# Rebalancing the rotary-embedding multiplies and the low-half query split between the Pool and Vector engines in the attention projection

A Trainium2 kernel in raw Bass, reviewed for correctness before it was run.

## The reference

~~~python
import numpy as np
import jax
import jax.numpy as jnp
def _softmax(x, axis=-1):
    return jax.nn.softmax(x, axis=axis)
def _gelu(x):
    return jax.nn.gelu(x, approximate=True)
def _silu(x):
    return jax.nn.silu(x)
def _sigmoid(x):
    return jax.nn.sigmoid(x)
def _layernorm(x, axis=-1, eps=1e-05):
    m = jnp.mean(x, axis=axis, keepdims=True)
    v = jnp.var(x, axis=axis, keepdims=True)
    return (x - m) / jnp.sqrt(v + eps)
def _scatter_add(tgt, idx, src, axis=0):
    return tgt.at[idx].add(src)
def _segment_sum(src, seg, n):
    return jax.ops.segment_sum(src, seg, n)
kernel_name = 'mk_seq_postln_d1_jaxref_r4_f3922a'
def setup_inputs(seed: int=0):
    np.random.seed(seed)
    _w = jnp.asarray
    def _L0_attn_setup():
        import jax, jax.numpy as jnp
        import numpy as np
        B, SEQ, EMBED, HEADS = (1, 1024, 1024, 16)
        HEAD_DIM = EMBED // HEADS
        ROT = 64
        MASKED_BIAS = -1000000000.0
        def _rotate_every_two(x):
            x1 = x[..., ::2]
            x2 = x[..., 1::2]
            return jnp.stack((-x2, x1), axis=-1).reshape(x.shape)
        def _apply_rope(x, sin, cos):
            sin = jnp.repeat(sin, 2, axis=-1)[None, :, None, :]
            cos = jnp.repeat(cos, 2, axis=-1)[None, :, None, :]
            return x * cos + _rotate_every_two(x) * sin
        key = jax.random.key(seed)
        ks = jax.random.split(key, 5)
        s = 0.02
        return {'hidden_states': jax.random.normal(ks[0], (B, SEQ, EMBED), jnp.float32), 'w_q': jax.random.normal(ks[1], (EMBED, EMBED), jnp.float32) * s, 'w_k': jax.random.normal(ks[2], (EMBED, EMBED), jnp.float32) * s, 'w_v': jax.random.normal(ks[3], (EMBED, EMBED), jnp.float32) * s, 'w_out': jax.random.normal(ks[4], (EMBED, EMBED), jnp.float32) * s}
    _L0_attn_in = _L0_attn_setup()
    def _L0_ffn_setup():
        import jax, jax.numpy as jnp
        import numpy as np
        key = jax.random.key(seed)
        k1, k2, k3 = jax.random.split(key, 3)
        B, S, D_in, D_out = (4, 512, 1024, 1024)
        x = jax.random.normal(k1, (B, S, D_in), dtype=jnp.float32)
        weight = jax.random.randint(k2, (D_out, D_in), -32, 32, dtype=jnp.int32).astype(jnp.int8)
        scales = (jax.random.uniform(k3, (D_out,), dtype=jnp.float32) * 0.002 + 0.0005).astype(jnp.float16)
        return {'x': x, 'weight': weight, 'scales': scales}
    _L0_ffn_in = _L0_ffn_setup()
    _d = {'L0_attn_hidden_states': _L0_attn_in['hidden_states'], 'L0_attn_w_q': _L0_attn_in['w_q'], 'L0_attn_w_k': _L0_attn_in['w_k'], 'L0_attn_w_v': _L0_attn_in['w_v'], 'L0_attn_w_out': _L0_attn_in['w_out'], 'L0_ffn_weight': _L0_ffn_in['weight'], 'L0_ffn_scales': _L0_ffn_in['scales']}
    _x0 = _d['L0_attn_hidden_states']
    _d['L0_attn_hidden_states'] = jax.random.normal(jax.random.fold_in(jax.random.key(seed), 1), (4, 512, 1024), dtype=_x0.dtype)
    del _x0
    return _d
def reference(L0_attn_hidden_states, L0_attn_w_q, L0_attn_w_k, L0_attn_w_v, L0_attn_w_out, L0_ffn_weight, L0_ffn_scales):
    def _L0_attn_ref(hidden_states, w_q, w_k, w_v, w_out):
        import jax, jax.numpy as jnp
        import numpy as np
        B, SEQ, EMBED, HEADS = (1, 1024, 1024, 16)
        HEAD_DIM = EMBED // HEADS
        ROT = 64
        MASKED_BIAS = -1000000000.0
        def _rotate_every_two(x):
            x1 = x[..., ::2]
            x2 = x[..., 1::2]
            return jnp.stack((-x2, x1), axis=-1).reshape(x.shape)
        def _apply_rope(x, sin, cos):
            sin = jnp.repeat(sin, 2, axis=-1)[None, :, None, :]
            cos = jnp.repeat(cos, 2, axis=-1)[None, :, None, :]
            return x * cos + _rotate_every_two(x) * sin
        Bt, S, E = hidden_states.shape
        q = (hidden_states @ w_q.T).reshape(Bt, S, HEADS, HEAD_DIM)
        k = (hidden_states @ w_k.T).reshape(Bt, S, HEADS, HEAD_DIM)
        v = (hidden_states @ w_v.T).reshape(Bt, S, HEADS, HEAD_DIM)
        inv_freq = 1.0 / 10000.0 ** (jnp.arange(0, ROT, 2, dtype=jnp.float32) / ROT)
        sinusoid = jnp.arange(S, dtype=jnp.float32)[:, None] * inv_freq[None, :]
        sin, cos = (jnp.sin(sinusoid), jnp.cos(sinusoid))
        q = jnp.concatenate([_apply_rope(q[..., :ROT], sin, cos), q[..., ROT:]], axis=-1)
        k = jnp.concatenate([_apply_rope(k[..., :ROT], sin, cos), k[..., ROT:]], axis=-1)
        q = q.transpose(0, 2, 1, 3).astype(jnp.float32)
        k = k.transpose(0, 2, 1, 3).astype(jnp.float32)
        v = v.transpose(0, 2, 1, 3)
        scores = jnp.einsum('bhqd,bhkd->bhqk', q, k)
        causal = jnp.tril(jnp.ones((S, S), dtype=bool))[None, None]
        scores = jnp.where(causal, scores, MASKED_BIAS)
        scores = scores / jnp.sqrt(jnp.float32(HEAD_DIM))
        attn = jax.nn.softmax(scores, axis=-1).astype(v.dtype)
        out = jnp.einsum('bhqk,bhkd->bhqd', attn, v)
        out = out.transpose(0, 2, 1, 3).reshape(Bt, S, E)
        return out @ w_out.T
    def _L0_ffn_ref(x, weight, scales):
        import jax, jax.numpy as jnp
        import numpy as np
        w_dequant = weight.astype(jnp.float32) * scales.astype(jnp.float32)[:, None]
        return jnp.einsum('bsi,oi->bso', x, w_dequant)
    x = L0_attn_hidden_states
    x = _layernorm(x + _L0_attn_ref(x, L0_attn_w_q, L0_attn_w_k, L0_attn_w_v, L0_attn_w_out), axis=-1)
    x = _layernorm(x + _L0_ffn_ref(x, L0_ffn_weight, L0_ffn_scales), axis=-1)
    return x
_drawn_inputs = setup_inputs
def setup_inputs(seed=0):
    import zlib
    import numpy as np
    out = dict(_drawn_inputs(seed))
    spreads = {}
    factors = {}
    for name, (base, spread) in spreads.items():
        noise = np.random.default_rng([zlib.crc32(name.encode()), seed]).standard_normal(out[name].shape)
        drawn = base * np.exp(spread * noise) if base else spread * noise
        out[name] = jnp.asarray(drawn.astype(out[name].dtype))
    for name, factor in factors.items():
        out[name] = (out[name] * factor).astype(out[name].dtype)
    return out
~~~

## The kernel before

This version failed with a data race:

~~~text
RaceCondition: Serialization hazard (Pool instruction with Q7 core 4 reading SBUF partitions 64-79 then Pool instruction with Q7 core 0 reading SBUF partitions 64-79): the earlier instruction is Pool instruction #23 and engine Pool is only synchronized with Pool instructions through #19 when the current instruction issues; two Q7 cores both reading, or both writing, the same 16 SBUF partitions at the same time can corrupt data and hang the Pool engine (seen on trn2 hardware). Make the Pool engine wait for the earlier instruction's completion before it issues the current one.
Earlier instruction:
I-746 :  PL TensorTensor wait:S[w_hi_ready]>=8 out=[dt.float32r@w_lo1_set:[[1024, 128], [1, 1024]]] in=[dt.float32@w_raw1_set:[[1024, 128], [1, 1024]], dt.float32@w_hi1_set:[[1024, 128], [1, 1024]]] op=AluOpType.subtract  update:S[w_ready]++1
Current instruction:
I-750 :  PL TensorTensor wait:S[qk_hi_ready]>=3 out=[dt.float32r@q_st_set+263680:[[4096, 64], [1, 512]]] in=[dt.float32@qk_raw0_set+32768:[[512, 64], [1, 512]], dt.float32@q_st_set+263168:[[4096, 64], [1, 512]]] op=AluOpType.subtract  update:S[q_lo_ready]++1
~~~

Parts that the change does not touch are left out, as marked.

~~~python
from contextlib import ExitStack
import concourse.bass as bass
from concourse import mybir
F32 = mybir.dt.float32
F32R = mybir.dt.float32r
F16 = mybir.dt.float16
I8 = mybir.dt.int8
I32 = mybir.dt.int32
ACT = mybir.ActivationFunctionType
ALU = mybir.AluOpType
P = 128
BATCHES, SEQ, EMBED = 4, 512, 1024
HEADS, HEAD_DIM = 16, 64
GROUPS = 4
GROUP_HEADS = HEADS // GROUPS
TOK_TILES = SEQ // P
E_TILES = EMBED // P
TASKS = TOK_TILES * GROUP_HEADS
UNIT = 1024
G_UNITS, WO_UNITS, W8_UNITS, X_UNITS = 6, 8, 8, 4
HALF = EMBED // 2
SCALE = float(HEAD_DIM) ** -0.5
MASKED = -1.0e30
EPS = 1e-05
QKU, VU = 4, 2
ROUNDS = 2 * (4 + 2)
PAIRS = TASKS // 2
UNITS = TASKS // 4
STEPS = TASKS + 4
def layer_program(nc, x_units, x_rows, w_units, w8_units, scales, cos_table, sin_table, out):
    ctx = ExitStack()
    with ctx:
        def sb(name, shape, dt=F32):
            return ctx.enter_context(nc.sbuf_tensor(name, shape, dt))
        def pb(name):
            return ctx.enter_context(nc.psum_tensor(name, [P, 512], F32))
        def sem(name):
            return ctx.enter_context(nc.semaphore(name))
# ... lines 39 to 46 left out
        y = [sb(f"y{t}", [P, EMBED]) for t in range(TOK_TILES)]
        k_st = sb("k_st", [P, GROUP_HEADS, SEQ], F32R)
        q_st = sb("q_st", [P, GROUP_HEADS, 2, SEQ], F32R)
        qk_raw = [sb(f"qk_raw{u}", [P, SEQ]) for u in range(QKU)]
        w8_words = [raw[:, :].bitcast(I32) for raw in qk_raw]
        w8 = [words.bitcast(I8).rearrange("p (u c) -> p u c", u=2) for words in w8_words]
        qk_swap = [sb(f"qk_swap{i}", [P, SEQ]) for i in range(2)]
        cos_sb = sb("cos_sb", [P, SEQ])
        sin_sb = sb("sin_sb", [P, SEQ])
        v_sb = sb("v_sb", [P, TOK_TILES, GROUP_HEADS, 2 * HEAD_DIM], F32R)
        prob = [sb(f"prob{i}", [P, SEQ]) for i in range(3)]
        pt_hi = [sb(f"pt_hi{i}", [P, TOK_TILES, 2 * P], F32R) for i in range(2)]
# ... lines 59 to 83 left out
        stored = [sem(f"stored{t}") for t in range(TOK_TILES)]
        swapped = [sem(f"swapped{i}") for i in range(2)]
        tables_loaded = sem("tables_loaded")
        w8_loaded = sem("w8_loaded")
        consts_ready = sem("consts_ready")
# ... lines 89 to 93 left out
        qk_evacuated = sem("qk_evacuated")
        sin_mul, cos_mul, roped = sem("sin_mul"), sem("cos_mul"), sem("roped")
        qk_hi_ready, q_ready, k_ready = sem("qk_hi_ready"), sem("q_ready"), sem("k_ready")
        q_lo_ready = sem("q_lo_ready")
        v_hi_ready, v_ready = sem("v_hi_ready"), sem("v_ready")
        s_done, max_done, exp_done = sem("s_done"), sem("max_done"), sem("exp_done")
# ... lines 100 to 112 left out
        def task(tau):
            i = TOK_TILES - 1 - 2 * (tau // PAIRS) - tau % 2
            return i, tau // 2 % GROUP_HEADS, P * (i + 1)
        def unit_tiles(w):
            return slice(2, 4) if w < UNITS // 2 else slice(0, 2)
        def v_parts(tiles, part):
            blocks = v_sb[:, tiles, :, :].rearrange("p t (a j) (c d) -> p (t a) (j c) d", j=2, c=2)
            return blocks[:, :, 0:4:3, :] if part == "hi" else blocks[:, :, 1:3, :]
        def head_rows(j):
            return slice(j * HEAD_DIM, (j + 1) * HEAD_DIM), slice(j * 2 * P, (j + 1) * 2 * P)
        def g_pos(m, tails):
# ... lines 124 to 126 left out
        G_SLOT = [0, 1, 0, 1, 2, 3]
        SPLIT_STEP = {2: 4, 3: 7, 4: 8, 5: 10}
        AHEAD_STEP = {0: 13, 1: 16}
        ROUND_STEP = [13, 14, 17, 18]
# ... lines 131 to 146 left out
        def _(sp):
# ... lines 148 to 158 left out
            def swap_qk(m, u):
                sp.wait_ge(qk_evacuated, m * QKU + (u + 1))
                for q in range(4):
                    sp.dma_start(qk_swap[u % 2][32 * q:32 * q + 32, :],
                                  qk_raw[u][32 * (q ^ 1):32 * (q ^ 1) + 32, :]).then_inc(swapped[u % 2], 16)
            def loads(g, m, tails, ahead):
                def unit(k):
# ... lines 166 to 182 left out
            def prologue():
# ... lines 184 to 189 left out
                load_x(0, 3)
                sp.dma_start(cos_sb[:, :], cos_table).then_inc(tables_loaded, 16)
                sp.dma_start(sin_sb[:, :], sin_table).then_inc(tables_loaded, 16)
                sp.dma_start(scale_raw, scales.partition_broadcast(P)).then_inc(tables_loaded, 16)
                loads(GROUPS - 1, 0, 0, "first")
                for t in range(TOK_TILES):
# ... lines 196 to 200 left out
                    for x in range(2):
                        load_x(b + 1, x)
                if fill:
                    loads(g, m, tails, ahead)
                if last_x:
                    for x in range(2, X_UNITS):
                        load_x(b + 1, x)
            def tail(b, groups):
                for w in range(2, WO_UNITS):
                    if w == 4:
                        sp.wait_ge(q_ready, groups * GROUP_HEADS)
                        sp.wait_ge(consts_ready, 1)
                        sp.wait_ge(k_ready, groups * GROUP_HEADS)
                        sp.wait_ge(consts_ready, 1)
                        for i in range(QKU):
                            sp.dma_start(w8_words[i], w8_units[i, :, :]).then_inc(w8_loaded, 16)
                    load_w(GROUPS * G_UNITS + w, wo_pos(groups, b) + w, w)
                if groups is not BATCHES * GROUPS:
                    for k in range(2):
                        load_w(k, wo_pos(groups, b) + WO_UNITS + k, k)
                for t in range(TOK_TILES):
                    sp.wait_ge(z_done, b * TOK_TILES + (t + 1))
                    sp.wait_ge(consts_ready, 1)
                    sp.dma_start(out[b * TOK_TILES + t, :, :], y[t][:, :]).then_inc(stored[t], 16)
                if groups is not BATCHES * GROUPS:
                    for t in range(TOK_TILES):
                        sp.wait_ge(stored[t], b * 16 + 16)
                        sp.wait_ge(consts_ready, 1)
                        load_rows(b + 1, t)
            program(body, tail, prologue, sp)
            for t in range(TOK_TILES):
                sp.wait_ge(stored[t], BATCHES * 16)
        @block.gpsimd
        def _(pool):
            def split_lo(pos, loads, unit, slot):
                pool.wait_ge(w_hi_ready, pos + 1)
                nc.gpsimd.tensor_tensor(w_lo[slot][:, :], w_raw[unit % 2][:, :], f32(w_hi[slot][:, :]),
                                        ALU.subtract).then_inc(w_ready, 1)
            def rotate_sin(m, u):
                pool.wait_ge(swapped[u % 2], (m * 2 + u // 2 + 1) * 64)
                if isinstance(m, int) and m == 0 and u == 0:
                    pool.wait_ge(tables_loaded, 48)
                nc.gpsimd.tensor_tensor(qk_swap[u % 2][:, :], qk_swap[u % 2][:, :], sin_sb[:, :],
                                        ALU.mult).then_inc(sin_mul, 1)
            def q_low(m, u):
                for j in range(2):
                    rows, head = head_rows(j)[0], u // 2 * 2 + j
                    pool.wait_ge(qk_hi_ready, m * ROUNDS + (ROUNDS // 2 * (u // 2) + 2 * j + 1))
                    nc.gpsimd.tensor_tensor(q_st[rows, head, 1, :], qk_raw[u][rows, :],
                                            f32(q_st[rows, head, 0, :]), ALU.subtract).then_inc(q_lo_ready, 1)
            def group(m, tails, ahead_m, ahead):
                for s in range(STEPS + 2):
                    for k, at in SPLIT_STEP.items():
                        if at == s and m is not None:
                            split_lo(g_pos(m, tails) + k, None, k, G_SLOT[k])
                    for k, at in AHEAD_STEP.items():
                        if at == s and ahead:
                            split_lo(g_pos(ahead_m, tails) + k, None, k, k)
                    if s >= 6 and s % 3 == 0 and (s - 6) // 3 < QKU and m is not None:
                        rotate_sin(m, (s - 6) // 3)
                    if m is not None and s in (17, 19):
                        q_low(m, s - 17)
            def prologue():
                nc.gpsimd.memset(mask[:, :], 0.0).then_inc(consts_step, 1)
                nc.gpsimd.memset(ident[:, :], 0.0).then_inc(consts_step, 1)
                nc.gpsimd.memset(minus_half[:, :], -0.5).then_inc(consts_step, 1)
                pool.wait_ge(consts_step, 3)
                nc.gpsimd.affine_select(out=mask[:, SEQ - P:SEQ], in_=mask[:, SEQ - P:SEQ],
                                        compare_op=ALU.is_ge, fill=MASKED, base=0, pattern=[[-1, P]],
                                        channel_multiplier=1).then_inc(consts_step, 1)
                nc.gpsimd.affine_select(out=ident[:, :], in_=ident[:, :], compare_op=ALU.not_equal, fill=1.0,
                                        base=0, pattern=[[-1, P]], channel_multiplier=1).then_inc(consts_step, 1)
                pool.wait_ge(consts_step, 5)
                nc.gpsimd.memset(turn[:, :], 0.0).then_inc(consts_ready, 1)
                for k in range(2):
                    split_lo(k, None, k, k)
                group(0, 0, 1, "group")
            def body(b, g, ahead, fill=True, new_x=False, last_x=False):
                n = b * GROUPS + g
                group(n + 1 if fill else None, b, n + 2, ahead)
            def tail(b, groups):
                for w in range(2, WO_UNITS):
                    split_lo(wo_pos(groups, b) + w, None, w, w % 4)
                def rsqrt(which, t):
                    pool.wait_ge(ve_done, b * 8 + (4 * which + t + 1))
                    nc.gpsimd.tensor_tensor(rstd[:, t:t + 1], var_eps[:, t:t + 1], minus_half[:, :],
                                            ALU.pow).then_inc(rstd_ready, 1)
                for t in range(TOK_TILES):
                    rsqrt(0, t)
                for t in range(TOK_TILES - 1):
                    rsqrt(1, t)
                if groups is not BATCHES * GROUPS:
                    for k in range(2):
                        pool.wait_ge(w8_free, b * 3 + (k + 1))
                        split_lo(wo_pos(groups, b) + WO_UNITS + k, None, k, k)
                rsqrt(1, TOK_TILES - 1)
            program(body, tail, prologue, pool)
        @block.scalar
        def _(act):
            def copy(dst, src):
# ... lines 301 to 306 left out
            def split_g(m, tails, k):
                if not (isinstance(m, int) and m == 0 and k in (0, 1, 4, 5)):
                    if k < 4:
                        act.wait_ge(qk_done, m * QKU + (k - 1))
                    else:
                        act.wait_ge(v_done, m * VU)
                split_hi(g_loads(m, tails, k), k, G_SLOT[k])
            def split_x(b, x):
                if not isinstance(b, int) or b > 0:
                    if x < X_UNITS - 1:
                        act.wait_ge(x_used, (b * GROUPS - 1) * 3 + (x + 1))
                    else:
                        act.wait_ge(v_done, b * GROUPS * VU)
                act.wait_ge(x_loaded[x % 2], (b * 2 + x // 2 + 1) * 16)
                copy(x_hi[:, 2 * x:2 * x + 2, :], x_raw[x % 2][:, :].rearrange("p (e s) -> p e s", e=2))\
                    .then_inc(x_hi_ready, 1)
            def evacuate_qk(m, u):
                act.wait_ge(qk_done, m * QKU + (u + 1))
                if u >= 2:
                    act.wait_ge(roped, m * QKU + (u - 1))
                elif not (isinstance(m, int) and m == 0):
                    act.wait_ge(q_ready, m * GROUP_HEADS)
                    act.wait_ge(k_ready, m * GROUP_HEADS)
                copy(qk_raw[u][:, :], u_ps[u % 2][:, :]).then_inc(qk_evacuated, 1)
            def qk_round(m, u):
                act.wait_ge(roped, m * QKU + (u + 1))
                if not (isinstance(m, int) and m == 0):
                    act.wait_ge(s_done, m * TASKS - (4 if u < 2 else 0))
                for j in range(2):
                    rows, head = head_rows(j)[0], u // 2 * 2 + j
                    if u % 2 == 0:
                        for to in (rows, head_rows(1 - j)[0]):
                            copy(q_st[to, head, 0, :], qk_raw[u][rows, :]).then_inc(qk_hi_ready, 1)
                    else:
                        copy(k_st[rows, head, :], qk_raw[u][rows, :]).then_inc(qk_hi_ready, 1)
            def v_round(m, v):
                act.wait_ge(v_done, m * VU + (v + 1))
                if not (isinstance(m, int) and m == 0):
                    act.wait_ge(pv_done, m * PAIRS + ((4 if v == 0 else 8) - PAIRS))
                tiles = slice(2, 4) if v == 0 else slice(0, 2)
                copy(v_parts(tiles, "hi"), u_ps[v][:, :].rearrange("p (a j d) -> p a j d", j=2, d=HEAD_DIM))\
                    .then_inc(v_hi_ready, 1)
# ... lines 349 to 361 left out
            def o_move(n, w):
                act.wait_ge(pv_done, n * PAIRS + (2 * w + 2))
                for j in range(2):
                    rows, cols = head_rows(j)
                    copy(o_part[rows, :], o_ps[w % 2][head_rows(1 - j)[0], cols]).then_inc(o_part_ready, 1)
            def ot_round(g, n, w):
                act.wait_ge(o_sum_done, n * UNITS * 2 + (2 * w + 2))
# ... lines 369 to 371 left out
            def group(n, b, g, m, tails, ahead_m, ahead, last_x):
                for s in range(STEPS + 2):
                    if m is not None and s % 3 == 0 and 1 <= s // 3 <= QKU:
                        evacuate_qk(m, s // 3 - 1)
                    if n is not None and 2 <= s < TASKS + 2:
# ... lines 377 to 386 left out
                    for k, at in AHEAD_STEP.items():
                        if at == s and ahead == "group":
                            split_g(ahead_m, tails, k)
                        if at == s and ahead == "wo":
                            act.wait_ge(qk_done, ahead_m * QKU + (k - 1))
                            split_hi(g_loads(ahead_m, tails, k), k, k)
                    if m is not None and s == 16:
                        v_round(m, 0)
                    if m is not None and s in ROUND_STEP:
                        qk_round(m, ROUND_STEP.index(s))
                    if last_x and s >= 17 and s - 17 < X_UNITS:
                        split_x(b + 1, s - 17)
                    if m is not None and s == STEPS:
                        v_round(m, 1)
            def prologue():
# ... lines 402 to 407 left out
                group(None, 0, 0, 0, 0, 1, "group", False)
                act.wait_ge(tables_loaded, 48)
                copy(scale_sb[:, :], scale_raw).then_inc(scale_ready, 1)
            def body(b, g, ahead, fill=True, new_x=False, last_x=False):
                n = b * GROUPS + g
                group(n, b, g, n + 1 if fill else None, b, n + 2, ahead, last_x)
            def tail(b, groups):
                for w in range(2, WO_UNITS):
                    if w < 4:
                        act.wait_ge(v_done, groups * VU)
                    elif w < 7:
                        act.wait_ge(wo_slot_free, b * 5 + (w - 3))
                    else:
                        act.wait_ge(op_done, b * 8 + 4)
                    split_hi(groups * (G_UNITS // 2) + b * (WO_UNITS // 2) + w // 2, w, w % 4)
                def int8_weights(f):
                    if f % 4 < 2:
                        act.wait_ge(wo_slot_free, b * 5 + (f % 4 + 4))
                    else:
                        act.wait_ge(op_done, b * 8 + 8)
                    act.wait_ge(w8_loaded, b * 64 + 64)
                    slot = w_hi[f] if f < 4 else w_lo[f - 4]
                    copy(slot[:, :], w8[f // 2][:, f % 2, :]).then_inc(w8_ready, 1)
                def x1t_round(t):
                    for k in range(2):
                        act.wait_ge(x1tt_done, b * 8 + (2 * t + k + 1))
                        copy(ot_hi[:, t, 4 * k:4 * k + 4, :], u_ps[k][:, :].rearrange("p (e q) -> p e q", e=4))\
                            .then_inc(x1t_hi_ready, 1)
                for f in W8_ORDER[:4]:
                    int8_weights(f)
                x1t_round(0)
                for f in W8_ORDER[4:]:
                    int8_weights(f)
                for t in range(1, TOK_TILES):
                    x1t_round(t)
                if groups is not BATCHES * GROUPS:
                    for k in range(2):
                        act.wait_ge(ffn_done, b * 8 + 7)
                        split_hi(groups * (G_UNITS // 2) + (b + 1) * (WO_UNITS // 2) + k // 2, k, k)
            program(body, tail, prologue, act)
        @block.vector
        def _(dve):
            def x_low(b, x):
                dve.wait_ge(x_hi_ready, b * X_UNITS + (x + 1))
                nc.vector.tensor_tensor(x_lo[:, 2 * x:2 * x + 2, :],
                                        x_raw[x % 2][:, :].rearrange("p (e s) -> p e s", e=2),
                                        f32(x_hi[:, 2 * x:2 * x + 2, :]), ALU.subtract).then_inc(x_ready, 1)
            def rotate_cos(m, u):
                dve.wait_ge(swapped[u % 2], (m * 2 + u // 2 + 1) * 64)
                if isinstance(m, int) and m == 0 and u == 0:
                    dve.wait_ge(tables_loaded, 48)
                nc.vector.tensor_tensor(qk_raw[u][:, :], qk_raw[u][:, :], cos_sb[:, :], ALU.mult)\
                    .then_inc(cos_mul, 1)
            def rotate_add(m, u):
                dve.wait_ge(sin_mul, m * QKU + (u + 1))
                dve.wait_ge(cos_mul, m * QKU + (u + 1))
                nc.vector.tensor_tensor(qk_raw[u][:, :], qk_raw[u][:, :], qk_swap[u % 2][:, :], ALU.add)\
                    .then_inc(roped, 1)
            def k_low(m, u):
                for j in range(2):
                    rows, other, head = head_rows(j)[0], head_rows(1 - j)[0], u // 2 * 2 + j
                    dve.wait_ge(qk_hi_ready, m * ROUNDS + (ROUNDS // 2 * (u // 2) + 4 + j + 1))
                    nc.vector.tensor_tensor(k_st[other, head, :], qk_raw[u][rows, :], f32(k_st[rows, head, :]),
                                            ALU.subtract).then_inc(k_ready, 1)
            def q_low_double(m, u):
                for j in range(2):
                    rows, other, head = head_rows(j)[0], head_rows(1 - j)[0], u + j
                    dve.wait_ge(q_lo_ready, m * GROUP_HEADS + (u + j + 1))
                    nc.vector.tensor_copy(q_st[other, head, 1, :], f32(q_st[rows, head, 1, :])).then_inc(q_ready, 1)
            def v_low(m, v):
                tiles = slice(2, 4) if v == 0 else slice(0, 2)
                dve.wait_ge(v_hi_ready, m * VU + (v + 1))
                nc.vector.tensor_tensor(v_parts(tiles, "lo"),
                                        u_ps[v][:, :].rearrange("p (a j d) -> p a j d", j=2, d=HEAD_DIM),
                                        f32(v_parts(tiles, "hi")), ALU.subtract).then_inc(v_ready, 1)
            def row_max(n, tau):
                w = task(tau)[2]
                dve.wait_ge(s_done, n * TASKS + (tau + 1))
                nc.vector.memset(turn[:, tau % 2:tau % 2 + 1], 0.0).then_inc(max_done, 1)
                dve.wait_ge(consts_ready, 1)
                nc.vector.tensor_tensor_reduce(out=prob[tau % 3][:, 0:w], in0=s_ps[tau % 2][:, 0:w],
                                               in1=mask[:, SEQ - w:SEQ], scale=-SCALE, scalar=3.0e38,
                                               op0=ALU.add, op1=ALU.min,
                                               accum_out=neg_max[:, tau % 2:tau % 2 + 1]).then_inc(max_done, 1)
            def normalise_p(n, tau):
                dve.wait_ge(exp_done, n * TASKS + (tau + 1))
                w, col = task(tau)[2], slice(tau % 2, tau % 2 + 1)
                nc.vector.reciprocal(row_rec[:, col], row_sum[:, col]).then_inc(rec_done, 1)
                dve.wait_ge(rec_done, n * TASKS + (tau + 1))
                nc.vector.tensor_scalar(prob[tau % 3][:, 0:w], prob[tau % 3][:, 0:w], row_rec[:, col], None,
                                        ALU.mult).then_inc(norm_done, 1)
            def pt_low(n, tau):
                i, p = task(tau)[0], tau // 2
                block = (slice(None), slice(0, i + 1), slice(i % 2 * P, i % 2 * P + P))
                dve.wait_ge(pt_hi_ready, n * TASKS + (tau + 1))
                nc.vector.tensor_tensor(pt_lo[p % 2][block],
                                        t_ps[tau % 2][:, 0:(i + 1) * P].rearrange("p (k q) -> p k q", q=P),
                                        f32(pt_hi[p % 2][block]), ALU.subtract).then_inc(pt_ready, 1)
            def o_add(n, w):
                if w >= 1:
                    dve.wait_ge(ot_ready, n * UNITS + w)
                dve.wait_ge(o_part_ready, n * UNITS * 2 + (2 * w + 2))
                for j in range(2):
                    rows, cols = head_rows(j)
                    nc.vector.tensor_tensor(o_sum[rows, :], o_ps[w % 2][rows, cols], o_part[rows, :], ALU.add)\
                        .then_inc(o_sum_done, 1)
            def ot_low(g, n, w):
                block = (slice(None), unit_tiles(w), bass.ds(g * 2 + w % 2, 1), slice(None))
                dve.wait_ge(ot_hi_ready, n * UNITS + (w + 1))
                dve.wait_ge(o_sum_done, n * UNITS * 2 + (2 * w + 2))
                nc.vector.tensor_tensor(ot_lo[block].rearrange("p t e q -> p t (e q)"),
                                        o_sum[:, :].rearrange("p (t q) -> p t q", q=P),
                                        f32(ot_hi[block].rearrange("p t e q -> p t (e q)")), ALU.subtract)\
                    .then_inc(ot_ready, 1)
            def group(n, b, g, m, last_x):
                for s in range(STEPS + 2):
                    if n is not None and s < TASKS:
                        row_max(n, s)
                    if n is not None and 1 <= s <= TASKS:
                        normalise_p(n, s - 1)
                    if n is not None and 2 <= s < TASKS + 2:
                        pt_low(n, s - 2)
                    if n is not None and s >= 8 and s % 4 == 0:
                        o_add(n, (s - 8) // 4)
                    if n is not None and s >= 9 and s % 4 == 1:
                        ot_low(g, n, (s - 9) // 4)
                    if m is not None and s >= 6 and s % 3 == 0 and (s - 6) // 3 < QKU:
                        rotate_cos(m, (s - 6) // 3)
                    if m is not None and s >= 7 and (s - 7) % 3 == 0 and (s - 7) // 3 < QKU:
                        rotate_add(m, (s - 7) // 3)
                    if m is not None and s == 16:
                        v_low(m, 0)
                    if m is not None and s - 1 in (ROUND_STEP[1], ROUND_STEP[3]):
                        k_low(m, ROUND_STEP.index(s - 1))
                    if m is not None and s in (19, 21):
                        q_low_double(m, s - 19)
                    if last_x and s >= 18 and s - 18 < X_UNITS:
                        x_low(b + 1, s - 18)
                    if m is not None and s == STEPS:
                        v_low(m, 1)
            def prologue():
                for x in range(X_UNITS):
                    x_low(0, x)
                group(None, 0, 0, 0, False)
            def body(b, g, ahead, fill=True, new_x=False, last_x=False):
                n = b * GROUPS + g
                group(n, b, g, n + 1 if fill else None, last_x)
            def tail(b, groups):
                def half_stats(t, h, seen):
                    nc.vector.bn_stats(stats[:, t, 6 * h:6 * h + 6], y[t][:, h * HALF:(h + 1) * HALF])\
                        .then_inc(stats_done, 1)
                def row_stats(which, t, stats_seen):
                    dve.wait_ge(stats_done, b * 16 + stats_seen)
                    nc.vector.memset(turn[:, 2 + t:3 + t], 0.0).then_inc(mv_done, 1)
                    nc.vector.bn_aggr(mean_var[:, t, :], stats[:, t, :]).then_inc(mv_done, 1)
                    dve.wait_ge(mv_done, b * 16 + 2 * (4 * which + t + 1))
                    nc.vector.tensor_scalar(var_eps[:, t:t + 1], mean_var[:, t, 1:2], EPS, None, ALU.add)\
                        .then_inc(ve_done, 1)
                def normalise(which, t, ready):
                    dve.wait_ge(rstd_ready, b * 8 + (4 * which + t + 1))
                    nc.vector.tensor_scalar(y[t][:, :], y[t][:, :], mean_var[:, t, 0:1], rstd[:, t:t + 1],
                                            ALU.subtract, ALU.mult).then_inc(ready, 1)
                def x1t_low(t):
                    for k in range(2):
                        dve.wait_ge(x1t_hi_ready, b * 8 + (2 * t + k + 1))
                        nc.vector.tensor_tensor(ot_lo[:, t, 4 * k:4 * k + 4, :],
                                                u_ps[k][:, :].rearrange("p (e q) -> p e q", e=4),
                                                f32(ot_hi[:, t, 4 * k:4 * k + 4, :]), ALU.subtract)\
                            .then_inc(x1t_ready, 1)
                for q in range(2 * TOK_TILES):
                    h, t = q // TOK_TILES, q % TOK_TILES
                    if h == 0:
                        dve.wait_ge(y_loaded[t], b * 16 + 16)
                    cols = slice(h * HALF, (h + 1) * HALF)
                    dve.wait_ge(op_done, b * 8 + (q + 1))
                    nc.vector.tensor_tensor(y[t][:, cols], op_ps[h][t][:, :], y[t][:, cols], ALU.add)\
                        .then_inc(op_added, 1)
                    dve.wait_ge(op_added, b * 8 + (q + 1))
                    half_stats(t, h, None)
                    if h == 1:
# ... lines 588 to 592 left out
                normalise(0, TOK_TILES - 1, x1_done)
                dve.wait_ge(scale_ready, 1)
                for t in range(TOK_TILES):
                    for h in range(2):
                        q = 2 * t + h + 1
                        cols = slice(h * HALF, (h + 1) * HALF)
                        dve.wait_ge(ffn_done, b * 8 + q)
                        nc.vector.tensor_tensor(z_mul_sb[h][:, :], t_ps[h][:, :], scale_sb[:, cols], ALU.mult)\
                            .then_inc(z_mul, 1)
                        dve.wait_ge(z_mul, b * 8 + q)
                        nc.vector.tensor_tensor(y[t][:, cols], z_mul_sb[h][:, :], y[t][:, cols], ALU.add)\
                            .then_inc(z_added, 1)
                        dve.wait_ge(z_added, b * 8 + q)
                        half_stats(t, h, None)
                        if h == 0 and t + 1 < TOK_TILES:
# ... lines 608 to 611 left out
                normalise(1, TOK_TILES - 1, z_done)
            program(body, tail, prologue, dve)
        @block.tensor
        def _(pe):
# ... lines 616 to 619 left out
            def project_qk(m, tails, u, e, new_x_batch):
                if e == 0:
                    pe.wait_ge(w_ready, g_pos(m, tails) + (u + 1))
                    if u >= 2:
                        pe.wait_ge(qk_evacuated, m * QKU + (u - 1))
                    elif not (isinstance(m, int) and m == 0):
                        pe.wait_ge(v_ready, m * VU + (u - 1))
                if u == 0 and new_x_batch is not None and e % 2 == 0:
# ... lines 628 to 634 left out
            def project_v(m, tails, v, half, e):
                t = (2 if v == 0 else 0) + half
                if e == 0 and half == 0:
                    pe.wait_ge(w_ready, g_pos(m, tails) + G_UNITS)
                    pe.wait_ge(qk_evacuated, m * QKU + (3 + v))
                width = GROUP_HEADS * HEAD_DIM
                slot, cols = 2 + e // 4, slice((e % 4) * width, (e % 4 + 1) * width)
                tok = slice(t * P, (t + 1) * P)
# ... lines 643 to 649 left out
            def fill_pieces(m, tails, new_x_batch):
                pieces = []
                for u in range(QKU):
                    pieces += [(project_qk, (m, tails, u, e, new_x_batch)) for e in range(E_TILES)]
                for v in range(VU):
# ... lines 655 to 657 left out
            def piece_range(s):
                u, third = s // 3, s % 3
                if u < QKU:
                    cut = [0, 3, 6, 8]
                    return u * 8 + cut[third], u * 8 + cut[third + 1]
                first = 8 * QKU + 4 * (s - 3 * QKU)
                return first, first + 4
            def scores(n, tau):
                i, j, w = task(tau)
                if tau % 4 == 0 and tau < PAIRS:
                    pe.wait_ge(q_ready, n * GROUP_HEADS + (tau // 2 + 2))
                    pe.wait_ge(k_ready, n * GROUP_HEADS + (tau // 2 + 2))
                if tau >= 2:
                    pe.wait_ge(max_done, n * TASKS * 2 + 2 * (tau - 1))
                tok, bank = slice(i * P, (i + 1) * P), s_ps[tau % 2][:, 0:w]
                nc.tensor.matmul(bank, q_st[:, j, 1, tok], k_st[:, j, 0:w], start=True, stop=False)
                nc.tensor.matmul(bank, q_st[:, j, 0, tok], k_st[:, j, 0:w], start=False, stop=True)\
                    .then_inc(s_done, 1)
            def transpose_p(n, tau):
# ... lines 677 to 684 left out
            def weigh_values(n, p):
# ... lines 686 to 693 left out
                for k in range(i + 1):
                    q = slice(0 if k < i else P, 2 * P)
                    nc.tensor.matmul(o[:, q], v_sb[:, k, j, :], pt_lo[p % 2][:, k, q], start=p % 2 == 0 and k == 0,
                                     stop=False)
# ... lines 698 to 700 left out
            def group(n, b, m, tails, new_x_batch):
                pieces = fill_pieces(m, tails, new_x_batch) if m is not None else []
                for s in range(STEPS):
                    late = s == 0 and n is not None and new_x_batch is None
# ... lines 705 to 720 left out
            def body(b, g, ahead, fill=True, new_x=False, last_x=False):
                n = b * GROUPS + g
                group(n, b, n + 1 if fill else None, b, b + 1 if new_x else None)
            def tail(b, groups):
                def transpose_x1(t):
# ... lines 726 to 755 left out
                for t in range(TOK_TILES):
                    pe.wait_ge(x1t_ready, b * 8 + (2 * t + 2))
                    for h in range(2):
                        if t >= 1:
                            pe.wait_ge(z_mul, b * 8 + (2 * t + h - 1))
                        for e in range(E_TILES):
                            f = 4 * h + e // 2
                            if t == 0 and e % 2 == 0:
                                pe.wait_ge(w8_ready, b * 8 + (W8_ORDER.index(f) + 1))
                            slot = w_hi[f] if f < 4 else w_lo[f - 4]
                            cols = slice((e % 2) * HALF, (e % 2 + 1) * HALF)
                            nc.tensor.matmul(t_ps[h][:, :], ot_lo[:, t, e, :], slot[:, cols],
# ... lines 768 to 776 left out
def kernel(**inputs):
# ... lines 778 to 786 left out
    def qk_unit(w, g, pair):
        rows = w[(GROUP_HEADS * g + 2 * pair) * HEAD_DIM:][:2 * HEAD_DIM]
        rows = rows.reshape(2, HEAD_DIM // 2, 2, EMBED).transpose(0, 2, 1, 3).reshape(P, E_TILES, P)
        return rows.transpose(2, 1, 0).reshape(P, UNIT)
    def v_unit(g, half):
        width = GROUP_HEADS * HEAD_DIM
        rows = wv[g * width:(g + 1) * width].reshape(width, E_TILES, P)[:, 4 * half:4 * half + 4]
        return rows.transpose(2, 1, 0).reshape(P, UNIT)
    def out_unit(w, u):
        h, e = u // 4, 2 * (u % 4)
        rows = w[h * HALF:(h + 1) * HALF].reshape(HALF, E_TILES, P)[:, e:e + 2]
        return rows.transpose(2, 1, 0).reshape(P, UNIT)
    units = []
    for g in [1, 2, 3, 0]:
# ... lines 801 to 819 left out
    args = [nc.dram_tensor(k, v.shape, mybir.dt.from_np(v.dtype), kind="ExternalInput").ap()
            for k, v in arrays.items()]
    out = nc.dram_tensor("out", (BATCHES * TOK_TILES, P, EMBED), F32, kind="ExternalOutput").ap()
# ... lines 823 to 826 left out
~~~

## The change

The rotary step for each query/key unit now runs both multiplies on Pool: `rotate` multiplies the swapped copy by the sine table and the raw unit by the cosine table, each over all 128 partitions. Vector keeps the add. The low part of the query split moves from Pool to Vector, where `q_low` computes the 64-row remainder, waits for it and copies it into the other 64 rows. Pool thus never issues a half-height instruction, and Vector handles query and key remainders one step after the Scalar round that produces the high parts.

~~~diff
--- before.py
+++ after.py
@@ -235,20 +235,16 @@
             def split_lo(pos, loads, unit, slot):
                 pool.wait_ge(w_hi_ready, pos + 1)
                 nc.gpsimd.tensor_tensor(w_lo[slot][:, :], w_raw[unit % 2][:, :], f32(w_hi[slot][:, :]),
                                         ALU.subtract).then_inc(w_ready, 1)
-            def rotate_sin(m, u):
+            def rotate(m, u):
                 pool.wait_ge(swapped[u % 2], (m * 2 + u // 2 + 1) * 64)
                 if isinstance(m, int) and m == 0 and u == 0:
                     pool.wait_ge(tables_loaded, 48)
                 nc.gpsimd.tensor_tensor(qk_swap[u % 2][:, :], qk_swap[u % 2][:, :], sin_sb[:, :],
                                         ALU.mult).then_inc(sin_mul, 1)
-            def q_low(m, u):
-                for j in range(2):
-                    rows, head = head_rows(j)[0], u // 2 * 2 + j
-                    pool.wait_ge(qk_hi_ready, m * ROUNDS + (ROUNDS // 2 * (u // 2) + 2 * j + 1))
-                    nc.gpsimd.tensor_tensor(q_st[rows, head, 1, :], qk_raw[u][rows, :],
-                                            f32(q_st[rows, head, 0, :]), ALU.subtract).then_inc(q_lo_ready, 1)
+                nc.gpsimd.tensor_tensor(qk_raw[u][:, :], qk_raw[u][:, :], cos_sb[:, :], ALU.mult)\
+                    .then_inc(cos_mul, 1)
             def group(m, tails, ahead_m, ahead):
                 for s in range(STEPS + 2):
                     for k, at in SPLIT_STEP.items():
                         if at == s and m is not None:
@@ -256,11 +252,9 @@
                     for k, at in AHEAD_STEP.items():
                         if at == s and ahead:
                             split_lo(g_pos(ahead_m, tails) + k, None, k, k)
                     if s >= 6 and s % 3 == 0 and (s - 6) // 3 < QKU and m is not None:
-                        rotate_sin(m, (s - 6) // 3)
-                    if m is not None and s in (17, 19):
-                        q_low(m, s - 17)
+                        rotate(m, (s - 6) // 3)
             def prologue():
                 nc.gpsimd.memset(mask[:, :], 0.0).then_inc(consts_step, 1)
                 nc.gpsimd.memset(ident[:, :], 0.0).then_inc(consts_step, 1)
                 nc.gpsimd.memset(minus_half[:, :], -0.5).then_inc(consts_step, 1)
@@ -451,14 +445,8 @@
                 dve.wait_ge(x_hi_ready, b * X_UNITS + (x + 1))
                 nc.vector.tensor_tensor(x_lo[:, 2 * x:2 * x + 2, :],
                                         x_raw[x % 2][:, :].rearrange("p (e s) -> p e s", e=2),
                                         f32(x_hi[:, 2 * x:2 * x + 2, :]), ALU.subtract).then_inc(x_ready, 1)
-            def rotate_cos(m, u):
-                dve.wait_ge(swapped[u % 2], (m * 2 + u // 2 + 1) * 64)
-                if isinstance(m, int) and m == 0 and u == 0:
-                    dve.wait_ge(tables_loaded, 48)
-                nc.vector.tensor_tensor(qk_raw[u][:, :], qk_raw[u][:, :], cos_sb[:, :], ALU.mult)\
-                    .then_inc(cos_mul, 1)
             def rotate_add(m, u):
                 dve.wait_ge(sin_mul, m * QKU + (u + 1))
                 dve.wait_ge(cos_mul, m * QKU + (u + 1))
                 nc.vector.tensor_tensor(qk_raw[u][:, :], qk_raw[u][:, :], qk_swap[u % 2][:, :], ALU.add)\
@@ -468,13 +456,17 @@
                     rows, other, head = head_rows(j)[0], head_rows(1 - j)[0], u // 2 * 2 + j
                     dve.wait_ge(qk_hi_ready, m * ROUNDS + (ROUNDS // 2 * (u // 2) + 4 + j + 1))
                     nc.vector.tensor_tensor(k_st[other, head, :], qk_raw[u][rows, :], f32(k_st[rows, head, :]),
                                             ALU.subtract).then_inc(k_ready, 1)
-            def q_low_double(m, u):
+            def q_low(m, u):
                 for j in range(2):
-                    rows, other, head = head_rows(j)[0], head_rows(1 - j)[0], u + j
-                    dve.wait_ge(q_lo_ready, m * GROUP_HEADS + (u + j + 1))
-                    nc.vector.tensor_copy(q_st[other, head, 1, :], f32(q_st[rows, head, 1, :])).then_inc(q_ready, 1)
+                    rows, head, q = head_rows(j)[0], u + j, m * GROUP_HEADS + (u + j + 1)
+                    dve.wait_ge(qk_hi_ready, m * ROUNDS + (ROUNDS // 2 * (u // 2) + 2 * j + 1))
+                    nc.vector.tensor_tensor(q_st[rows, head, 1, :], qk_raw[u][rows, :],
+                                            f32(q_st[rows, head, 0, :]), ALU.subtract).then_inc(q_lo_ready, 1)
+                    dve.wait_ge(q_lo_ready, q)
+                    nc.vector.tensor_copy(q_st[head_rows(1 - j)[0], head, 1, :], f32(q_st[rows, head, 1, :]))\
+                        .then_inc(q_ready, 1)
             def v_low(m, v):
                 tiles = slice(2, 4) if v == 0 else slice(0, 2)
                 dve.wait_ge(v_hi_ready, m * VU + (v + 1))
                 nc.vector.tensor_tensor(v_parts(tiles, "lo"),
@@ -530,18 +522,15 @@
                     if n is not None and s >= 8 and s % 4 == 0:
                         o_add(n, (s - 8) // 4)
                     if n is not None and s >= 9 and s % 4 == 1:
                         ot_low(g, n, (s - 9) // 4)
-                    if m is not None and s >= 6 and s % 3 == 0 and (s - 6) // 3 < QKU:
-                        rotate_cos(m, (s - 6) // 3)
                     if m is not None and s >= 7 and (s - 7) % 3 == 0 and (s - 7) // 3 < QKU:
                         rotate_add(m, (s - 7) // 3)
                     if m is not None and s == 16:
                         v_low(m, 0)
-                    if m is not None and s - 1 in (ROUND_STEP[1], ROUND_STEP[3]):
-                        k_low(m, ROUND_STEP.index(s - 1))
-                    if m is not None and s in (19, 21):
-                        q_low_double(m, s - 19)
+                    if m is not None and s - 1 in ROUND_STEP:
+                        u = ROUND_STEP.index(s - 1)
+                        (q_low if u % 2 == 0 else k_low)(m, u)
                     if last_x and s >= 18 and s - 18 < X_UNITS:
                         x_low(b + 1, s - 18)
                     if m is not None and s == STEPS:
                         v_low(m, 1)
~~~

## The check

The check is the build for the chip, then a run in the instruction-level simulator with its race detector on. The run must end, and the outputs must be finite and agree with the reference within bounds. The ways it can end:

A. it passes
B. a data race: two accesses to the same memory (SBUF, PSUM or DRAM) that nothing orders, a PSUM bank conflict among them
C. a semaphore race: a wait that different increments can meet, or an increment or clear that is not ordered with a wait and can change what the wait sees
D. deadlock or hang: instructions wait on each other for ever, whether the build finds the cycle, the simulator stops, or the run times out
E. NaN or inf turns up in an output or on the way
F. wrong values: finite, but they differ from the reference by more than the check allows
G. a read of memory that was never written or still holds another tile's data, or an access out of bounds
H. the build refuses the kernel: no space, an operand or instruction that the hardware rules do not allow, or a check of the builder such as low-precision accumulation
I. the chip stops the program with an error

## The review, before the run

**Pool core overlap, the earlier failure.** The old `q_low` read rows 64–127 as a 64-partition operand, so core 0 touched partitions normally served by core 4. The Trainium skill's GPSIMD page says consecutive Pool instructions do not synchronise the cores. Every remaining Pool operand shown (`split_lo`, `rotate`, the memsets and selects, `rsqrt`) starts at partition 0 and spans 128. Each core therefore keeps its own 16 partitions.

**`qk_raw[u]` and `qk_swap`.**
- Scalar evacuates, SP issues four swap DMAs, and Pool waits `swapped[u % 2] >= (m * 2 + u // 2 + 1) * 64`. That is 4×16 per unit and two units per semaphore per group.
- This wait precedes both multiplies, so the in-place cosine write follows every DMA read.
- Unit 2 cannot add to `swapped[0]` early: its evacuation waits `roped >= 4m+1`, which follows unit 0's multiplies.
- `rotate_add` waits `sin_mul` and `cos_mul` at `4m+u+1`, and Pool raises each once per unit.
- Pool still waits `tables_loaded >= 48` before its first use. Vector no longer reads `cos_sb`.

**`qk_hi_ready` counts.** Each group gives 4+2+4+2 = 12 = `ROUNDS`. `q_low` waits 1 and 3 for u=0, 7 and 9 for u=2. Those are the same-row copies of heads `u` and `u+1`. `k_low` waits 5, 6, 11, 12. All match Scalar's order.

**`q_st`.**
- The remainder goes to `[rows, head, 1]`. Then `dve.wait_ge(q_lo_ready, q)` with q = 4m+u+j+1 orders the copy, covering the same-engine read-after-write.
- Scalar's concurrent copies write slot 0, so they do not overlap.
- Old readers are finished: `qk_round` waits `s_done >= 16m-4` for heads 0 and 1 (last used at task 11) and `16m` for heads 2 and 3.
- Both inputs of the subtract start in the same quadrant, so the Vector hang pattern does not arise.

**Earlier `q_ready`: the place deserving least trust.** The first two increments move from Vector step 19 to step 14, the last two from 21 to 18. `scores(n, 0)` and `scores(n, 1)` have no `max_done` wait, so in the printed lines reuse of `s_ps` straight after another group rests on `q_ready` and `k_ready`. `k_ready >= 4n+2` comes from `k_low` at step 15. In that step `row_max(n-1, 15)` precedes it, and `row_max(n-1, 14)` ran in step 14. Both score banks are therefore free. `row_max` writes its masked result to `prob`, and no other visible read names `s_ps`. Hidden Tensor lines that leaned on the later `q_ready` would be exposed, but `norm_done` and `pt_ready` for the new group follow the whole old group in Vector order.

**Reuse of `qk_raw`.** `evacuate_qk(m, 0)` and the int8 load wait for all of `q_ready` and `k_ready`. Those now imply that Vector's reads are done. `k_low`'s count also covers Scalar's extra copies to the other rows.

**Deadlock.**
- Vector step 14 waits on Scalar step 13, which needs `roped` unit 0 (Vector step 7) and score task 11.
- Vector step 18 waits on Scalar step 17, which needs `roped` unit 2 (Vector step 13) and score task 15.
- Vector step 16 needs Pool step 15. Pool's split at step 13 needs the Scalar split that precedes that step's `qk_round`.
- `split_x` at Scalar step 17 comes after `qk_round`. No cycle is visible.
- Pool loses waits and gains none.

**Dropped Pool waits.** In the groups after the prologue's, `split_lo` slots are guarded through `w_hi_ready`, and Scalar first waits `qk_done` or `v_done`. Nothing visible used the removed `qk_hi_ready` wait as cover.

**Build and numerics.** Head index `u + j` equals the old `u // 2 * 2 + j` for u of 0 and 2. The float32r subtract has the form `k_low` already uses, and the arithmetic is unchanged.

Chances: A 80%, B 8%, C 2%, D 4%, E 1%, F 2%, G 1%, H 2%, I 0%.

Forecast: A

## The result

The version passed the check.

## Why

The earlier run decides the main point. Its report pairs two Pool instructions: a `split_lo` on `w_lo1_set` over 128 partitions, and a `TensorTensor` on `[4096, 64]` with input `qk_raw0_set+32768`. Rows of `qk_raw` hold 512 floats, so the offset 32768 is partition 64. `S[qk_hi_ready]>=3` is the old `q_low` wait for m = 0, u = 0, j = 1. A 64-row operand starting at partition 64 put core 0 on partitions 64-79 while core 4 could still be reading them for the split. Pool was synchronised only through #19, and the split was #23.

The new version gives Pool no such instruction. `rotate` uses `qk_swap[u % 2][:, :]`, `qk_raw[u][:, :]` and the tables over all 128 rows. `split_lo` is 128 rows too, as the report prints. In these, each core therefore stays on its own 16 partitions. A half-height cosine multiply starting at row 64 would bring the same hazard back (not run).

The moved cosine multiply writes `qk_raw[u]` in place, and SP's swap DMAs read the same rows. The wait at the top of `rotate`, `pool.wait_ge(swapped[u % 2], (m * 2 + u // 2 + 1) * 64)`, stands before both multiplies. It asks for all four DMAs of 16 each. A cosine multiply placed above that line could overwrite rows still being copied (not run). `rotate_add` still waits for both `sin_mul` and `cos_mul` at `m * QKU + (u + 1)`.

On Vector, the new `q_low` writes the remainder and then copies it to the other rows. Between them stands `dve.wait_ge(q_lo_ready, q)`, with q = 4m + u + j + 1 and one increment per remainder. The Trainium skill's VectorE page says that the drain between two instructions does not make a same-engine read after a write safe, so the drain cannot stand in for this line.

The wait on the high part is `2 * j + 1` within each half-round. For u = 0, Scalar copies head 0 to its own rows (1) and to the other rows (2), then head 1 to its own rows (3) and to the other rows (4). Head 1 therefore needs 3. A wait of `j + 1` would release at 2, before the copy that the subtract reads (not run).

`q_ready` now rises at Vector steps 14 and 18 instead of 19 and 21. The first two score tasks of a group have no `max_done` wait, but the first of them waits for `k_ready` as well, and the second follows it on Tensor. That comes from `k_low` at step 15, which Vector issues after `row_max` of tasks 14 and 15. Both score banks have been read by then. With `k_low` moved into step 14, ahead of task 15's `row_max`, that cover would be lost for the second bank, unless left-out Tensor lines hold it (not run).

Three things remain unsettled. No run separates the two moves, so it is not shown whether moving the cosine multiply mattered for correctness. The remedy named in the message, a Pool wait before `q_low`, was not run. Some Tensor and Scalar lines are left out, and the pass covers them only as a whole.

## On a chip

The pass does not show speed: the SBUF skill page says that a Vector instruction with two SBUF inputs and a Pool instruction that reads SBUF contend for a shared read port, and Pool now runs both rotary multiplies. Nothing shown settles whether the chip rounds the float32r high and low parts exactly as the simulator does.

## The review in hindsight

The forecast was right. The deciding step was reading the earlier report as a matter of start partition and height, then checking that no Pool instruction of the new version has the half-height form. The `q_ready` paragraph was also the right place to distrust. It found a cover in `k_ready` and the order of `row_max` before `k_low`, rather than in `q_ready` itself.

One statement went further than the printed declarations: "Every remaining Pool operand shown" was said to span 128 partitions, the memsets, selects and `rsqrt` among them. The declarations of `mask`, `ident`, `minus_half`, `rstd` and `var_eps` are in left-out lines. That the change leaves them as they were is no proof, since the earlier run stopped before the tail's `rsqrt`. Their use beside 128-row operands (`mask` with `prob`, `rstd` with `y`) and the pass are better ground.

## What to carry to other kernels

When a Pool instruction covers only part of the partitions and does not start at 0, work out which core serves which rows, and compare with the Pool instructions before and after it that no wait orders against it, even if both only read; here one more Pool instruction stood between the two in the report. Here, moving such work to Vector and keeping the remaining Pool work at full height removed the overlap. After the move, recheck every wait on the new engine: a same-engine read of what was just written still needs a wait or an explicit drain. Then follow each semaphore that now rises earlier to its waiters, and find what else holds them back.
